# A change to a kernel

A Trainium2 kernel in Tile for eight cores. Each change is traced through the code before it is run; then its result is given, and at the end why.

## The inputs

From the reference program:

~~~python
kernel_name = 'mk_seq_postln_d1_jaxref_r8_444841'
~~~

The reference program's inputs, by name, type and shape, before any split over the cores:

~~~text
L0_attn_x: bfloat16 [4, 1024, 128]
L0_attn_log_A_diag: bfloat16 [128, 16]
L0_attn_B_w: bfloat16 [16, 128]
L0_attn_C_w: bfloat16 [128, 16]
L0_attn_D_vec: bfloat16 [128]
L0_ffn_ln1_w: bfloat16 [128]
L0_ffn_ln1_b: bfloat16 [128]
L0_ffn_ln2_w: bfloat16 [128]
L0_ffn_ln2_b: bfloat16 [128]
L0_ffn_conv_w: bfloat16 [128, 1, 3]
L0_ffn_attn_w: bfloat16 [128, 384]
L0_ffn_proj_w: bfloat16 [128, 128]
L0_ffn_router_w: bfloat16 [128, 4]
L0_ffn_expert_wv: bfloat16 [4, 128, 1024]
L0_ffn_expert_proj: bfloat16 [4, 512, 128]
~~~

## The kernel

This version passes the check below.

~~~python
import numpy as np
import concourse.bass as bass
import concourse.tile as tile
from concourse import mybir
F32 = mybir.dt.float32
BF = mybir.dt.bfloat16
ALU = mybir.AluOpType
ACTF = mybir.ActivationFunctionType
AX = mybir.AxisListType
EPS = 1e-5
FULL = 31.9
SHIFT = (14.0 * float(np.sqrt(8.0)), -34.0 * float(np.sqrt(8.0)))
S8 = float(1.0 / np.sqrt(8.0))
def input_shard_spec():
    return {"L0_attn_x": (("core_a", "core_b"), None, None)}
def _tables():
    p = np.arange(128)
    ident = np.eye(128, dtype=np.float32)
    l = np.arange(8)
    j = p // 16
    negpow = np.where(l[None] >= j[:, None], -(l[None] - j[:, None]), -1e30).astype(np.float32)
    wscale = -(7 - j)[:, None].astype(np.float32)
    d16 = (p[:, None] % 16 == np.arange(16)[None]).astype(np.float32)
    negl = -np.broadcast_to(l[None] + 1.0, (128, 8)).astype(np.float32)
    d8 = (p[:, None] // 16 == np.arange(8)[None]).astype(np.float32)
    cst = np.concatenate([negpow, wscale, d16, negl, d8], 1).astype(np.float32)
    inv = 1.0 / 10000.0 ** (np.arange(0, 8, 2, dtype=np.float64) / 8)
    inv = np.concatenate([inv, inv])
    def rope(t):
        fr = t[..., None] * inv
        return [np.cos(fr).reshape(128, -1), np.sin(fr).reshape(128, -1)]
    ck = rope(p[:, None] + 128 * np.arange(8)[None])
    u = np.arange(64)
    bd = (p[:, None] // 8 == np.arange(16)[None]) / 256.0
    dyn = []
    for par in (0, 1):
        msk = np.where(p[:, None] <= 2 * u[None] + par, 3e38, 0.0)
        dyn.append(np.concatenate([msk] + rope(256 * np.arange(4)[None] + 2 * p[:, None] + par) + ck
                                  + [bd, -1.42 - 0.3 * np.log(2.0 * p[:, None] + par + 1.0)], 1))
    return cst, np.stack(dyn).reshape(256, -1).astype(np.float32)
def body(tc, ins, outs, dbg=None):
    nc = tc.nc
    cst_np, dyn_np = _tables()
    V, A, G, T, S = nc.vector, nc.scalar, nc.gpsimd, nc.tensor, nc.sync
    x_in = ins["L0_attn_x"]
    out = outs[0]
    pid = nc.partition_id()
    par = pid % 2
    with (
        tc.tile_pool(name="cst", bufs=1) as cp,
        tc.tile_pool(name="work", bufs=2) as wp,
        tc.tile_pool(name="pt", bufs=6) as ppool,
        tc.tile_pool(name="big", bufs=2, space=bass.MemoryType.PSUM) as bigp,
        tc.tile_pool(name="acc", bufs=1, space=bass.MemoryType.PSUM) as accp,
        tc.tile_pool(name="mid", bufs=3, space=bass.MemoryType.PSUM) as midp,
    ):
        def sb(name, shape, dt=F32):
            return cp.tile(shape, dt, name=name)
        def big(name):
            return bigp.tile([128, 1024], F32, name=name, tag="big")
        def mid(name, dt=F32):
            return midp.tile([128, 512 if dt == F32 else 1024], dt, name=name, tag="mid")
        sched = tc.manual_schedule()
        sched.__enter__()
        dma = lambda q, dst, src: q.dma_start(out=dst, in_=src)
        xt = sb("xt", [128, 1024], BF)
        lA = sb("lA", [128, 16], BF)
        Cw = sb("Cw", [128, 16], BF)
        rows = sb("rows", [48, 128], BF)
        rows2 = sb("rows2", [3, 128], BF)
        cst = sb("cst", [128, cst_np.shape[1]])
        convw = sb("convw", [128, 3], BF)
        wqkv = sb("wqkv", [128, 384], BF)
        dyn = sb("dyn", [128, dyn_np.shape[1]])
        projw = sb("projw", [128, 128], BF)
        rtw = sb("rtw", [128, 4], BF)
        ln2wb = sb("ln2wb", [128, 256], BF)
        wv = sb("wv", [128, 4, 1024], BF)
        ep = sb("ep", [128, 4, 4, 128], BF)
        dyn_d = nc.inline_tensor(dyn_np, name="dyn_t")
        fold16 = lambda t: t.flatten().rearrange("(g r) -> g r", g=16)
        dma(S, xt[:], x_in[0].rearrange("(c l) d -> c (l d)", l=8))
        dma(A, lA[:], ins["L0_attn_log_A_diag"][:, :])
        dma(S, rows[0:16, :], ins["L0_attn_B_w"][:, :])
        dma(A, cst[:], nc.inline_tensor(cst_np, name="cst_t")[:, :])
        dma(S, rows[16:32, :], fold16(ins["L0_attn_log_A_diag"][:, :]))
        dma(S, rows[32:48, :], fold16(ins["L0_attn_C_w"][:, :]))
        dma(A, Cw[:], ins["L0_attn_C_w"][:, :])
        dma(S, rows2[0:1, :], ins["L0_attn_D_vec"][:].unsqueeze(0))
        dma(S, rows2[1:2, :], ins["L0_ffn_ln1_w"][:].unsqueeze(0))
        dma(S, rows2[2:3, :], ins["L0_ffn_ln1_b"][:].unsqueeze(0))
        dma(S, convw[:], ins["L0_ffn_conv_w"][:, 0, :])
        dma(S, wqkv[:], ins["L0_ffn_attn_w"][:, :])
        dma(S, dyn[:], dyn_d[bass.ds(par * 128, 128), :])
        dma(S, projw[:], ins["L0_ffn_proj_w"][:, :])
        dma(S, rtw[:], ins["L0_ffn_router_w"][:, :])
        dma(S, ln2wb[:, 0:128], ins["L0_ffn_ln2_w"][:].partition_broadcast(128))
        dma(S, ln2wb[:, 128:256], ins["L0_ffn_ln2_b"][:].partition_broadcast(128))
        ln2c = sb("ln2c", [128, 2], BF)
        dma(S, ln2c[:, 0:1], ins["L0_ffn_ln2_w"][:].unsqueeze(1))
        dma(S, ln2c[:, 1:2], ins["L0_ffn_ln2_b"][:].unsqueeze(1))
        dma(S, wv[:], ins["L0_ffn_expert_wv"][:, :, :].rearrange("e c f -> c e f"))
        for e in range(4):
            dma(S, ep[:, :, e, :], ins["L0_ffn_expert_proj"][e].rearrange("(t f) c -> f t c", t=4))
        o = [0]
        def take(n):
            r = cst[:, o[0]:o[0] + n]
            o[0] += n
            return r
        negpow, wscale, d16, negl, d8 = take(8), take(1), take(16), take(8), take(8)
        ident_t = sb("ident", [128, 128])
        ident = ident_t[:]
        G.memset(ident, 0.0)
        G.affine_select(out=ident, in_=ident, compare_op=ALU.not_equal, fill=1.0, base=0, pattern=[[-1, 128]], channel_multiplier=1)
        identb = sb("identb", [128, 128], BF)
        warm = sb("warm", [128, 512], BF)
        V.memset(warm[:], 0.0)
        Zb = sb("Zb", [128, 240], BF)
        V.memset(Zb[:], 0.0)
        Bz = sb("Bz", [128, 129])
        V.memset(Bz[:, 0:1], 0.0)
        dec = sb("dec", [128, 16, 128])
        V.memset(dec[:, :, 0:1], 0.0)
        hT = sb("hT", [128, 1026])
        V.memset(hT[:, 0:2], 0.0)
        Vst = sb("Vst", [128, 8, 16, 32], BF)
        V.memset(Vst[:, :, :, 16:32], 1.0)
        V.tensor_copy(out=identb[:], in_=ident)
        epsc = sb("epsc", [128, 2])
        G.memset(epsc[:, 0:1], -0.5)
        heat = accp.tile([128, 512], F32, name="heat", tag="O")
        def warmup(n, w=512, heat=heat):
            for _ in range(n):
                T.matmul(heat[:, 0:w], warm[:, 0:128], warm[:, 0:w], start=True, stop=True)
        warmup(5)
        rep = sb("rep", [128, 2, 8, 16], BF)
        V.tensor_copy(out=rep[:, 0], in_=lA[:].unsqueeze(1).to_broadcast([128, 8, 16]))
        G.tensor_copy(out=rep[:, 1], in_=Cw[:].unsqueeze(1).to_broadcast([128, 8, 16]))
        XT = sb("XT", [128, 8, 128], BF)
        ec_ps = mid("ec_ps", BF)
        xTv = [big("xT%d" % h)[:, 0:512].bitcast(BF) for h in range(2)]
        def xt_half(h):
            for l in range(4):
                T.transpose(xTv[h][:, l * 128:(l + 1) * 128], xt[:, (4 * h + l) * 128:(4 * h + l + 1) * 128], identb[:])
            V.tensor_copy(out=XT[:, 4 * h:4 * h + 4].rearrange("p a b -> p (a b)"), in_=xTv[h][:, 0:512])
        xt_half(0)
        warmup(1, 128)
        T.transpose(ec_ps[:, 0:128], rep[:, 0].rearrange("p a b -> p (a b)"), identb[:])
        xt_half(1)
        warmup(1, 256)
        pt_ps = mid("pt_ps", BF)
        T.transpose(pt_ps[:, 0:48], rows[:], identb[0:48, 0:48])
        ET = sb("ET", [128, 128])
        A.activation(ET[:], ec_ps[:, 0:128], ACTF.Exp)
        Gf = sb("Gf", [128, 128])
        A.activation(Gf[:], ET[:], ACTF.Exp, scale=wscale)
        W = sb("W", [128, 128, 16])
        def make_w(q):
            V.tensor_tensor(out=W[:, 32 * q:32 * q + 32], in0=Gf[:, 32 * q:32 * q + 32].unsqueeze(2).to_broadcast([128, 32, 16]),
                            in1=d16.unsqueeze(1).to_broadcast([128, 32, 16]), op=ALU.mult)
        V.tensor_copy(out=Zb[:, 112:128], in_=pt_ps[:, 0:16])
        make_w(0)
        P32 = sb("P32", [128, 32])
        A.copy(out=P32[:], in_=pt_ps[:, 16:48])
        E2 = sb("E2", [128, 16])
        A.activation(E2[:], P32[:, 0:16], ACTF.Exp)
        C2 = P32[:, 16:32]
        A8 = sb("A8", [128, 16])
        A.activation(A8[:], E2[:], ACTF.Exp, scale=-8.0)
        bt_ps = mid("bt_ps")
        warmup(1, 256)
        for j in range(8):
            T.matmul(bt_ps[:, 0:128], Zb[:, 112 - 16 * j:240 - 16 * j], XT[:, j], start=(j == 0), stop=(j == 7))
        warmup(1)
        def make_dec(q):
            A.copy(out=dec[:, 4 * q:4 * q + 4, 1:128], in_=A8[:, 4 * q:4 * q + 4].unsqueeze(2).to_broadcast([128, 4, 127]))
        A.copy(out=Bz[:, 1:129], in_=bt_ps[:, 0:128])
        Bt, Bs = Bz[:, 1:129], Bz[:, 0:128]
        make_dec(0)
        make_w(1)
        make_w(2)
        make_w(3)
        T.transpose(ec_ps[:, 128:256], rep[:, 1].rearrange("p a b -> p (a b)"), identb[:])
        T.transpose(pt_ps[:, 64:67], rows2[:], identb[0:3, 0:3])
        P3 = sb("P3", [128, 3])
        A.copy(out=P3[:], in_=pt_ps[:, 64:67])
        lw1, lb1 = P3[:, 1:2], P3[:, 2:3]
        CT = sb("CT", [128, 128])
        A.copy(out=CT[:], in_=ec_ps[:, 128:256])
        a2 = sb("a2", [128, 16, 8])
        G.tensor_tensor(out=a2[:], in0=E2[:].unsqueeze(2).to_broadcast([128, 16, 8]),
                        in1=negl.unsqueeze(1).to_broadcast([128, 16, 8]), op=ALU.mult)
        D1 = sb("D1", [128, 1])
        G.tensor_scalar(out=D1[:], in0=P3[:, 0:1], scalar1=1.0, scalar2=None, op0=ALU.add)
        dgf = sb("dgf", [128, 128])
        G.tensor_scalar(out=dgf[:], in0=ident, scalar1=D1[:], scalar2=None, op0=ALU.mult)
        dg = sb("dg", [128, 2, 128], BF)
        G.tensor_copy(out=dg[:, 0], in_=dgf[:])
        G.tensor_sub(out=dg[:, 1], in0=dgf[:], in1=dg[:, 0])
        A.activation(a2[:], a2[:], ACTF.Exp)
        G.tensor_tensor(out=a2[:], in0=a2[:], in1=C2.unsqueeze(2).to_broadcast([128, 16, 8]), op=ALU.mult)
        CA = sb("CA", [128, 16, 8, 8])
        def make_ca(h):
            G.tensor_tensor(out=CA[:, 8 * h:8 * h + 8].rearrange("p g l d -> p (g l) d"),
                            in0=a2[:, 8 * h:8 * h + 8].rearrange("p g l -> p (g l)").unsqueeze(2).to_broadcast([128, 64, 8]),
                            in1=d8.unsqueeze(1).to_broadcast([128, 64, 8]), op=ALU.mult)
        M = sb("M", [128, 8, 128])
        def make_m(l0):
            for l in range(l0, l0 + 4):
                A.activation(M[:, l], ET[:], ACTF.Exp, scale=negpow[:, l:l + 1])
            G.tensor_tensor(out=M[:, l0:l0 + 4], in0=M[:, l0:l0 + 4], in1=CT[:].unsqueeze(1).to_broadcast([128, 4, 128]), op=ALU.mult)
        make_dec(1)
        make_m(0)
        make_dec(2)
        make_ca(0)
        make_m(4)
        make_dec(3)
        make_ca(1)
        hc = sb("hc", [128, 1024])
        hcb = sb("hcb", [128, 2, 1024], BF)
        hcq = sb("hcq", [128, 4, 2, 128], BF)
        wkv = sb("wkv", [128, 384], BF)
        wq = sb("wq", [128, 256], BF)
        wq4 = wqkv[:].rearrange("d (k h t f) -> d k h t f", k=3, h=16, t=2)
        G.tensor_copy(out=wkv[:, 0:128], in_=wqkv[:, 128:256])
        G.tensor_copy(out=wkv[:, 256:384], in_=wqkv[:, 256:384])
        G.tensor_copy(out=wq[:, 0:128], in_=wqkv[:, 0:128])
        for k, dst in ((0, wq[:, 128:256]), (1, wkv[:, 128:256])):
            dv = dst.rearrange("d (h t f) -> d h t f", h=16, t=2)
            G.tensor_scalar(out=dv[:, :, 0, :], in0=wq4[:, k, :, 1, :], scalar1=-1.0, scalar2=None, op0=ALU.mult)
            G.tensor_copy(out=dv[:, :, 1, :], in_=wq4[:, k, :, 0, :])
        Kst = sb("Kst", [128, 4, 1024], BF)
        Qbd = sb("Qbd", [128, 4, 4, 4, 128], BF)
        XKs = []
        for i in range(2):
            XK = sb("XK%d" % i, [128, 3, 16, 32], BF)
            G.memset(XK[:, 0:2, :, 24:32], 1.0)
            G.memset(XK[:, 2, :, 24:32], 0.0)
            G.memset(XK[:, 2, :, 25], SHIFT[i])
            XKs.append(XK)
        Xm = sb("Xm", [128, 16, 32], BF)
        mq = sb("mq", [128, 2, 128])
        ones = sb("ones", [128, 128], BF)
        G.memset(ones[:], 1.0 / 256.0)
        convf = sb("convf", [128, 3])
        G.tensor_copy(out=convf[:], in_=convw[:])
        maskb = sb("maskb", [128, 128], BF)
        G.tensor_copy(out=maskb[:].rearrange("p (t u) -> p t u", t=2), in_=dyn[:, 0:64].unsqueeze(1).to_broadcast([128, 2, 64]))
        cosk, sink = dyn[:, 128:192], dyn[:, 192:256]
        bd16, cfew = dyn[:, 256:272], dyn[:, 272:273]
        GM = sb("GM", [128, 144], BF)
        ck4 = cosk.rearrange("p (t d) -> p t d", d=8)
        sk4 = sink.rearrange("p (t d) -> p t d", d=8)
        cq4 = dyn[:, 64:96].rearrange("p (a d) -> p a d", d=8)
        sq4 = dyn[:, 96:128].rearrange("p (a d) -> p a d", d=8)
        projf = sb("projf", [128, 128])
        G.tensor_copy(out=projf[:], in_=projw[:])
        rtf = sb("rtf", [128, 4])
        G.tensor_copy(out=rtf[:], in_=rtw[:])
        ln2cf = sb("ln2cf", [128, 2])
        G.tensor_copy(out=ln2cf[:], in_=ln2c[:])
        ln2f = sb("ln2f", [128, 256])
        G.tensor_copy(out=ln2f[:], in_=ln2wb[:])
        for a in range(4):
            G.memset(Qbd[:, a].rearrange("p m g k -> p (m g k)").bitcast(F32), 0.0)
        H = sb("H", [128, 16, 128])
        yb = [big("y%d" % b) for b in range(2)]
        yv = [yb[b][:, 0:512].rearrange("p (g l d) -> p g l d", g=8, l=8) for b in range(2)]
        M4 = M[:].rearrange("p l (g d) -> p g l d", d=8)
        U = []
        def ustep(q):
            U.append(mid("U%d" % q))
            for k in range(4):
                g = 4 * q + k
                T.matmul(U[q][:, k * 128:(k + 1) * 128], W[:, g * 8:(g + 1) * 8, :].rearrange("p a b -> p (a b)"), Bs, start=True, stop=True)
            V.tensor_tensor_scan(out=H[:, 4 * q:4 * q + 4].rearrange("p a b -> p (a b)"),
                                 data0=dec[:, 4 * q:4 * q + 4].rearrange("p a b -> p (a b)"),
                                 data1=U[q][:], initial=0.0, op0=ALU.mult, op1=ALU.add)
        def hca(q):
            for g in range(4 * q, 4 * q + 4):
                T.matmul(yb[g // 8][:, g % 8 * 64:g % 8 * 64 + 64], H[:, g], CA[:, g].rearrange("p l d -> p (l d)"), start=False, stop=False, skip_group_check=True)
        def skip(b):
            for l in range(8):
                for h in range(2):
                    T.matmul(yv[b][:, :, l, :], XT[:, l], dg[:, h, 64 * b:64 * b + 64], start=(l == 0 and h == 0), stop=False, skip_group_check=True)
        def inchunk(b):
            for l0 in (0, 4):
                T.matmul(yv[b][:, :, l0:l0 + 4, :], Bt, M4[:, 8 * b:8 * b + 8, l0:l0 + 4, :], start=False, stop=(l0 == 4), skip_group_check=True)
        ustep(0)
        ustep(1)
        ustep(2)
        ustep(3)
        skip(0)
        skip(1)
        hca(0)
        hca(1)
        inchunk(0)
        hca(2)
        hca(3)
        inchunk(1)
        warmup(15)
        st = sb("st", [128, 8, 2, 6])
        mv = sb("mv", [128, 8, 2])
        ysb = sb("ysb", [128, 16, 8, 8])
        tab = sb("tab", [128, 2])
        A.activation(tab[:, 0:1], epsc[:, 0:1], ACTF.Square)
        A.activation(tab[:, 1:2], tab[:, 0:1], ACTF.Sqrt)
        for l in range(8):
            V.bn_stats(out=st[:, l, 0], in_=yv[0][:, :, l, :])
        A.copy(out=ysb[:, 0:8].rearrange("p g l d -> p (g l d)"), in_=yb[0][:, 0:512])
        for l in range(8):
            V.bn_stats(out=st[:, l, 1], in_=yv[1][:, :, l, :])
        A.copy(out=ysb[:, 8:16].rearrange("p g l d -> p (g l d)"), in_=yb[1][:, 0:512])
        for l in range(8):
            V.bn_aggr(out=mv[:, l], in_=st[:, l])
        var = sb("var", [128, 2, 8])
        V.tensor_scalar(out=var[:, 0], in0=mv[:, :, 1], scalar1=1.0 + EPS, scalar2=EPS * EPS, op0=ALU.mult, op1=ALU.add)
        V.tensor_scalar(out=var[:, 1], in0=mv[:, :, 1], scalar1=EPS, scalar2=None, op0=ALU.add)
        r = sb("r", [128, 2, 8])
        A.activation(r[:], var[:], ACTF.Sqrt)
        V.reciprocal(out=r[:], in_=r[:])
        mr = sb("mr", [128, 2, 8])
        V.scalar_tensor_tensor(out=mr[:], in0=r[:], scalar=-1.0, in1=mv[:, :, 0].unsqueeze(1).to_broadcast([128, 2, 8]), op0=ALU.mult, op1=ALU.mult)
        h1 = sb("h1", [128, 8, 128])
        ysl = lambda l: ysb[:, :, l, :]
        hd8 = lambda ap: ap.rearrange("p (g d) -> p g d", d=8)
        for l in range(8):
            if l in (1, 4, 6):
                A.activation(hd8(h1[:, l]), ysl(l), ACTF.Identity, scale=r[:, 0, l:l + 1], bias=mr[:, 0, l:l + 1])
            else:
                V.tensor_scalar(out=hd8(h1[:, l]), in0=ysl(l), scalar1=mv[:, l, 0:1], scalar2=r[:, 0, l:l + 1], op0=ALU.subtract, op1=ALU.mult)
        A.activation(tab[:, 1:2], tab[:, 0:1], ACTF.Exp)
        tp = [big("tp%d" % h) for h in range(2)]
        for l in range(8):
            T.transpose(tp[l // 4][:, l % 4 * 128:l % 4 * 128 + 128], h1[:, l], ident)
        warmup(9)
        hTv = hT[:, 2:1026].rearrange("d (c l) -> d l c", l=8)
        def evac(a, h, eng):
            c = slice(32 * a, 32 * a + 32)
            dst, src = hTv[:, 4 * h:4 * h + 4, c], tp[h][:, 0:512].rearrange("d (l c) -> d l c", l=4)[:, :, c]
            if eng is V:
                V.tensor_scalar(out=dst, in0=src, scalar1=lw1, scalar2=lb1, op0=ALU.mult, op1=ALU.add)
            else:
                A.activation(dst, src, ACTF.Identity, scale=lw1, bias=lb1)
        x1 = sb("x1", [128, 8, 128])
        x1q = sb("x1q", [128, 4, 128])
        x1p = x1[:].rearrange("c (l p) d -> c l p d", p=2)
        def residual(ls):
            for l in ls:
                G.tensor_scalar(out=hd8(x1[:, l]), in0=ysl(l), scalar1=r[:, 1, l:l + 1], scalar2=mr[:, 1, l:l + 1], op0=ALU.mult, op1=ALU.add)
        def residual_out():
            for a in range(4):
                S.dma_start(out=x1q[:, a, :], in_=x1p[32 * a:32 * a + 32, :, bass.ds(par, 1), :])
        free = [3]
        def need(k):
            while free[0] < k:
                yield
            free[0] -= k
        hd = lambda ap: ap.rearrange("p (h d) -> p h d", d=8)
        bc = lambda ap: ap.unsqueeze(1).to_broadcast([128, 16, 8])
        class Prep:
            def __init__(self, a):
                self.a, self.s0, self.s1 = a, a * 256, a * 256 + 256
                self.XK = XKs[a % 2]
                self.XK2 = self.XK[:, 0:2].rearrange("p b h r -> p (b h) r")
            def wt(self, name, shape, dt=F32):
                return wp.tile(shape, dt, name="%s_%d" % (name, self.a), tag=name)
            def conv_dve(self):
                s0, s1 = self.s0, self.s1
                V.tensor_scalar(out=hc[:, s0:s1], in0=hT[:, s0:s1], scalar1=convf[:, 0:1], scalar2=None, op0=ALU.mult)
                for t in (1, 2):
                    V.scalar_tensor_tensor(out=hc[:, s0:s1], in0=hT[:, s0 + t:s1 + t], scalar=convf[:, t:t + 1], in1=hc[:, s0:s1], op0=ALU.mult, op1=ALU.add)
            def taps_act(self):
                s0, s1 = self.s0, self.s1
                self.tp = [hc[:, s0:s1], self.wt("tap1", [128, 256])[:], self.wt("tap2", [128, 256])[:]]
                for t in range(3):
                    A.activation(self.tp[t], hT[:, s0 + t:s1 + t], ACTF.Copy, scale=convf[:, t:t + 1])
            def taps_pool(self):
                s0, s1 = self.s0, self.s1
                self.tp = [hc[:, s0:s1], self.wt("tap1", [128, 256])[:], self.wt("tap2", [128, 256])[:]]
                for t in range(3):
                    G.tensor_tensor(out=self.tp[t], in0=hT[:, s0 + t:s1 + t], in1=convf[:, t:t + 1].to_broadcast([128, 256]), op=ALU.mult)
            def taps_sum(self):
                G.tensor_add(out=self.tp[0], in0=self.tp[0], in1=self.tp[1])
                G.tensor_add(out=self.tp[0], in0=self.tp[0], in1=self.tp[2])
            def hi(self, copy):
                copy(out=hcb[:, 0, self.s0:self.s1], in_=hc[:, self.s0:self.s1])
            def lo(self, eng):
                eng.tensor_sub(out=hcb[:, 1, self.s0:self.s1], in0=hc[:, self.s0:self.s1], in1=hcb[:, 0, self.s0:self.s1])
            def own(self, copy):
                copy(out=hcq[:, self.a], in_=hcb[:, :, self.s0:self.s1].rearrange("d e (r p) -> d e r p", p=2)[:, :, :, bass.ds(par, 1)])
            def project(self, KQ, ts=range(2)):
                self.KQ = KQ
                self.t1 = self.wt("t1", [128, 2, 16, 8])
                self.t2 = self.wt("t2", [128, 2, 16, 8])
                self.kf = self.wt("kf", [128, 3, 16, 8])
                self.u = [self.wt("u1", [128, 16, 8]), self.wt("u2", [128, 16, 8])]
                self.n2 = self.wt("n2", [128, 16])
                self.vv = [hd(KQ[b][:, 256:384]) for b in range(2)]
                for t in ts:
                    for e in range(2):
                        T.matmul(KQ[t][:, 0:384], hcb[:, e, self.s0 + t * 128:self.s0 + t * 128 + 128], wkv[:], start=(e == 0), stop=(e == 1))
                    for e in range(2):
                        T.matmul(KQ[t][:, 384:512], hcq[:, self.a, e], wq[:, t * 128:t * 128 + 128], start=(e == 0), stop=(e == 1), skip_group_check=True)
            def rope_k(self, b):
                a, KQ = self.a, self.KQ
                V.tensor_tensor(out=self.t1[:, b], in0=hd(KQ[b][:, 0:128]), in1=bc(ck4[:, 2 * a + b]), op=ALU.mult)
                V.tensor_tensor(out=self.t2[:, b], in0=hd(KQ[b][:, 128:256]), in1=bc(sk4[:, 2 * a + b]), op=ALU.mult)
            def rope_q(self, b):
                V.tensor_tensor(out=self.u[b][:], in0=hd(self.KQ[b][:, 384:512]), in1=bc((cq4, sq4)[b][:, self.a]), op=ALU.mult)
            def rope(self, b):
                self.rope_k(b)
                self.rope_q(b)
            def v_hi(self):
                for b in (1, 0):
                    A.copy(out=Vst[:, 2 * self.a + b, :, 0:8], in_=self.vv[b])
            def v_lo(self):
                for b in range(2):
                    V.tensor_sub(out=Vst[:, 2 * self.a + b, :, 8:16], in0=self.vv[b], in1=Vst[:, 2 * self.a + b, :, 0:8])
            def k_sum(self, eng):
                eng.tensor_add(out=self.kf[:, 0:2], in0=self.t1[:], in1=self.t2[:])
            def q_sum(self):
                G.tensor_add(out=self.kf[:, 2], in0=self.u[0][:], in1=self.u[1][:])
            def k_hi(self, copy):
                copy(out=self.XK2[:, :, 0:24].rearrange("p x (s d) -> p x s d", d=8)[:, :, 0:3:2],
                     in_=self.kf[:, 0:2].rearrange("p b h d -> p (b h) d").unsqueeze(2).to_broadcast([128, 32, 2, 8]))
            def k_lo(self, eng):
                eng.tensor_sub(out=self.XK2[:, :, 8:16], in0=self.kf[:, 0:2].rearrange("p b h d -> p (b h) d"), in1=self.XK2[:, :, 0:8])
            def q_hi(self):
                G.tensor_copy(out=self.XK[:, 2, :, 0:16].rearrange("p h (s d) -> p h s d", d=8), in_=self.kf[:, 2].unsqueeze(2).to_broadcast([128, 16, 2, 8]))
            def q_lo(self):
                G.tensor_sub(out=self.XK[:, 2, :, 16:24], in0=self.kf[:, 2], in1=self.XK[:, 2, :, 0:8])
            def q_turn(self, kp):
                self.kp = kp
                T.transpose(kp[:, 288:416], self.kf[:, 2].rearrange("p h d -> p (h d)"), ident)
                self.qT = self.wt("qT", [128, 128], BF)
            def q_turned(self, copy):
                copy(out=self.qT[:], in_=self.kp[:, 288:416])
            def moments(self):
                T.matmul(self.kp[:, 144:288], self.qT[:], GM[:], start=True, stop=True)
            def mean2(self):
                self.mu = self.kp[:, 272:288]
                self.mu2 = self.wt("mu2", [128, 16])
                A.activation(self.mu2[:], self.mu, ACTF.Square)
            def power(self):
                pr_ = self.wt("pr", [128, 16, 8])
                V.tensor_tensor(out=pr_[:], in0=hd(self.kp[:, 144:272]), in1=self.kf[:, 2], op=ALU.mult)
                V.tensor_reduce(out=self.n2[:], in_=pr_[:], axis=AX.X, op=ALU.add)
            def shift(self):
                V.tensor_sub(out=self.n2[:], in0=self.n2[:], in1=self.mu2[:])
                V.tensor_scalar(out=self.n2[:], in0=self.n2[:], scalar1=0.0, scalar2=None, op0=ALU.max)
                shi = self.wt("shi", [128, 16], mybir.dt.int32)
                V.tensor_scalar(out=shi[:], in0=self.n2[:].bitcast(mybir.dt.int32), scalar1=0.5, scalar2=float(0x1FBD1DF5), op0=ALU.mult, op1=ALU.add)
                V.scalar_tensor_tensor(out=self.XK[:, 2, :, 24], in0=shi[:].bitcast(F32), scalar=cfew if self.a == 0 else -2.8, in1=self.mu, op0=ALU.mult, op1=ALU.subtract)
            def k_turn(self, kt):
                self.kt = kt
                for m in range(4):
                    for b in range(2):
                        T.transpose(kt[:, m * 256 + b * 128:m * 256 + b * 128 + 128], self.XK[:, b, 4 * m:4 * m + 4, :].rearrange("p h r -> p (h r)"), identb[:])
            def k_stack(self, mh, copy):
                copy(out=Kst[:, mh:mh + 2, self.s0:self.s1], in_=self.kt[:, 256 * mh:256 * mh + 512].rearrange("p (m k) -> p m k", m=2))
            def q_stack_turn(self, qt):
                self.qt = qt
                for m in range(4):
                    T.transpose(qt[:, m * 128:m * 128 + 128], self.XK[:, 2, 4 * m:4 * m + 4, :].rearrange("p h r -> p (h r)"), identb[:])
            def q_stack(self, mh, copy):
                for g in range(4):
                    copy(out=Qbd[32 * g:32 * g + 32, self.a, mh:mh + 2, g], in_=self.qt[32 * g:32 * g + 32, 128 * mh:128 * mh + 256].rearrange("p (m k) -> p m k", m=2))
            def q_blocks(self):
                qs = self.wt("qs", [128, 512], BF)
                V.tensor_copy(out=qs[:], in_=self.qt[:, 0:512])
                for g in range(4):
                    V.tensor_copy(out=Qbd[32 * g:32 * g + 32, self.a, :, g], in_=qs[32 * g:32 * g + 32, :].rearrange("p (m k) -> p m k", m=4))
        def gram(p, kp):
            kb = sb("kb", [128, 2, 128], BF)
            V.tensor_copy(out=kb[:], in_=p.kf[:, 0:2].rearrange("p b h d -> p b (h d)"))
            warmup(2)
            for b in range(2):
                T.matmul(kp[:, 0:128], kb[:, b], kb[:, b], start=(b == 0), stop=(b == 1))
            for b in range(2):
                T.matmul(kp[:, 128:129], kb[:, b], p.XK[:, b, 0, 24:25], start=(b == 0), stop=(b == 1))
        def gram_mask(kp):
            V.tensor_tensor(out=hd(GM[:, 0:128]), in0=hd(kp[:, 0:128]), in1=bd16.unsqueeze(2).to_broadcast([128, 16, 8]), op=ALU.mult)
            V.tensor_scalar(out=GM[:, 128:144], in0=bd16, scalar1=kp[:, 128:129], scalar2=None, op0=ALU.mult)
        def prep_first():
            p, q, n2, n3 = [Prep(a) for a in range(4)]
            evac(0, 0, V)
            evac(0, 1, V)
            p.conv_dve()
            p.hi(V.tensor_copy)
            p.lo(V)
            p.own(V.tensor_copy)
            evac(1, 0, A)
            evac(1, 1, A)
            q.taps_act()
            for a in (2, 3):
                for h in range(2):
                    evac(a, h, A)
            residual(range(0, 6))
            q.taps_sum()
            p.project([mid("KQ0_0"), mid("KQ0_1")])
            p.rope(0)
            p.v_hi()
            p.rope(1)
            q.hi(A.copy)
            p.k_sum(V)
            p.q_sum()
            kp = mid("kp0")
            gram(p, kp)
            p.k_hi(A.copy)
            p.q_hi()
            p.q_turn(kp)
            p.q_turned(A.copy)
            q.lo(G)
            p.q_lo()
            p.k_lo(V)
            gram_mask(kp)
            q.own(V.tensor_copy)
            n2.taps_act()
            p.k_turn(big("kt0")[:, 0:512].bitcast(BF))
            p.moments()
            kq1 = big("KQ1")
            q.project([kq1[:, 0:512], kq1[:, 512:1024]])
            p.mean2()
            p.power()
            p.v_lo()
            p.k_stack(0, A.copy)
            p.k_stack(2, A.copy)
            q.v_hi()
            p.shift()
            p.q_stack_turn(mid("qt0", BF))
            residual(range(6, 8))
            residual_out()
            n2.taps_sum()
            n2.hi(G.tensor_copy)
            n2.lo(G)
            n2.own(G.tensor_copy)
            n3.taps_act()
            q.rope(0)
            p.q_stack(0, V.tensor_copy)
            p.q_stack(2, A.copy)
            st = [{"a": 0, "banks": b} for b in steps(0)]
            phase(st[0])
            q.rope_q(1)
            q.q_sum()
            q.rope_k(1)
            q.k_sum(G)
            q.v_lo()
            q.q_turn(mid("kp1"))
            q.q_turned(V.tensor_copy)
            phase(st[1])
            q.k_hi(A.copy)
            q.q_hi()
            q.k_lo(G)
            q.q_lo()
            q.moments()
            q.mean2()
            q.power()
            phase(st[2])
            q.shift()
            q.k_turn(mid("kt1", BF))
            phase(None)
            qt1 = mid("qt1", BF)
            q.q_stack_turn(qt1)
            KQ2 = [mid("KQ2_%d" % t) for t in range(2)]
            n2.project(KQ2, [0])
            n3.taps_sum()
            n3.hi(G.tensor_copy)
            n3.lo(G)
            n3.own(G.tensor_copy)
            q.k_stack(0, A.copy)
            q.k_stack(2, A.copy)
            n2.project(KQ2, [1])
            q.q_stack(0, V.tensor_copy)
            q.q_stack(2, V.tensor_copy)
            phase({"a": 1, "banks": steps(1)[0]})
            G.memset(n2.XK[:, 2, :, 25], SHIFT[1])
            n2.rope_q(0)
            n2.rope_q(1)
            n2.q_sum()
            n2.q_turn(mid("kp2"))
            n2.rope_k(0)
            n2.rope_k(1)
            n2.k_sum(G)
            n2.q_turned(V.tensor_copy)
            n2.v_hi()
            n2.v_lo()
            free[0] -= 1
            return n2, n3
        def finish(p):
            p.mean2()
            p.power()
            p.shift()
            free[0] += 1
            yield
            yield from need(1)
            p.k_turn(mid("kt%d" % p.a, BF))
            yield
            for mh in (0, 2):
                p.k_stack(mh, A.copy if p.a == 2 else V.tensor_copy)
            free[0] += 1
            yield from need(1)
            p.q_stack_turn(mid("qt%d" % p.a, BF))
            yield
            if p.a == 2:
                p.q_stack(0, V.tensor_copy)
                p.q_stack(2, V.tensor_copy)
            else:
                p.q_blocks()
            free[0] += 1
        def prep(p):
            a = p.a
            if a == 3:
                yield from need(2)
                p.project([mid("KQ%d_%d" % (a, t)) for t in range(2)])
                yield
                p.rope(0)
                p.rope(1)
                p.v_hi()
                p.v_lo()
                free[0] += 2
                p.k_sum(G)
                p.q_sum()
                yield
            if a == 3:
                yield from need(1)
                p.q_turn(mid("kp%d" % a))
                p.q_turned(V.tensor_copy)
            p.q_hi()
            p.k_hi(G.tensor_copy)
            p.q_lo()
            p.k_lo(G)
            yield
            p.moments()
            yield
            yield from finish(p)
        ob = sb("ob", [128, 4, 128], BF)
        rls = sb("rls", [128, 4, 16])
        okf = sb("okf", [128, 64])
        okb = sb("okb", [128, 64], BF)
        oks = sb("oks", [128, 1])
        flag = sb("flag", [128, 1], BF)
        flags = sb("flags", [128, 8, 1], BF)
        unsafe = sb("unsafe", [1, 1], mybir.dt.int32)
        ev = sb("ev", [128, 4, 8, 128], BF)
        ev2 = sb("ev2", [128, 4, 8, 128], BF)
        ov = out[:, :, :].rearrange("b (a q p) d -> a q b (p d)", a=4, p=2)
        def check_sums(cnt):
            rf = rls[:].rearrange("p a h -> p (a h)")
            G.tensor_scalar(out=okf[:], in0=rf, scalar1=1e-30, scalar2=None, op0=ALU.is_ge)
            G.tensor_scalar(out=okb[:], in0=rf, scalar1=1e30, scalar2=None, op0=ALU.is_le)
            G.tensor_tensor(out=okb[:], in0=okb[:], in1=okf[:], op=ALU.mult)
            yield
            T.matmul(cnt[:, 0:64], ones[:], okb[:], start=True, stop=True)
            yield
            V.tensor_reduce(out=oks[:], in_=cnt[:, 0:64], axis=AX.X, op=ALU.add)
            V.tensor_scalar(out=flag[:], in0=oks[:], scalar1=FULL, scalar2=None, op0=ALU.is_lt)
            yield
        def share(cc, n, dst, src, repeat):
            cc.remote_dma_broadcast_einops(dst, src, remote_sem=cc.sems[n], repeat=repeat)
            cc.wait_inc(cc.sems[n], 16, acquire=[dst])
        def send(cc, a, dst):
            share(cc, a, dst[:, a:a + 1], ob[:, a:a + 1], "R q a d -> S q a R d")
            for i, q in enumerate((S, A) if a >= 2 else (S,)):
                n = 4 if a < 2 else 2
                q.dma_start(out=ov[a][:, n * i:n * i + n], in_=dst[:, a, 2 * n * i:2 * n * i + 2 * n].rearrange("q (b p) d -> q b (p d)", p=2))
        def true_max(a):
            n = 256 * (a + 1)
            mx = wp.tile([128, 16], F32, name="tm%d" % a, tag="tm")
            for h in range(16):
                m, g = h // 4, h % 4
                sp = big("tm%d_%d" % (a, h))
                for k0 in range(0, n, 512):
                    k1 = min(n, k0 + 512)
                    T.matmul(sp[:, k0:k1], Qbd[32 * g:32 * g + 32, a, m, g], Kst[32 * g:32 * g + 32, m, k0:k1], start=True, stop=True)
                V.tensor_tensor(out=sp[:, n - 256:n], in0=sp[:, n - 256:n], in1=mq[:].rearrange("p i k -> p (i k)"), op=ALU.min)
                V.tensor_reduce(out=mx[:, h:h + 1], in_=sp[:, 0:n], axis=AX.X, op=ALU.max)
            V.tensor_scalar(out=Xm[:, :, 26], in0=mx[:], scalar1=-1.0, scalar2=None, op0=ALU.mult)
            V.scalar_tensor_tensor(out=Xm[:, :, 27], in0=mx[:], scalar=-1.0, in1=Xm[:, :, 26], op0=ALU.mult, op1=ALU.subtract)
            qt = mid("tq%d" % a, BF)[:, 0:512]
            for m in range(4):
                T.transpose(qt[:, m * 128:m * 128 + 128], Xm[:, 4 * m:4 * m + 4, :].rearrange("p h r -> p (h r)"), identb[:])
            for g in range(4):
                qv = Qbd[32 * g:32 * g + 32, a, :, g]
                V.tensor_tensor(out=qv, in0=qv, in1=qt[32 * g:32 * g + 32].rearrange("p (m k) -> p m k", m=4), op=ALU.add)
        def true_max_masks():
            V.memset(Xm[:], 0.0)
            V.memset(mq[:, 0], 3e38)
            V.memset(mq[:, 1], -3e38)
            mt = mid("mt", BF)
            T.transpose(mt[:, 0:128], maskb[:], identb[:])
            for i in range(2):
                rows_ = slice(64 * i, 64 * i + 64)
                V.tensor_scalar(out=mq[rows_, i], in0=mt[rows_, 0:128], scalar1=1.5e38, scalar2=2.0, op0=ALU.subtract, op1=ALU.mult)
        def rstd(dst, var):
            V.tensor_scalar(out=dst, in0=var, scalar1=EPS, scalar2=None, op0=ALU.add)
            G.tensor_tensor(out=dst, in0=dst, in1=epsc[:, 0:1], op=ALU.pow)
        def layer_stats(src, nm):
            s6 = wp.tile([128, 6], F32, name="s6" + nm, tag="s6")
            m2 = wp.tile([128, 2], F32, name="m2" + nm, tag="m2")
            rs = wp.tile([128, 1], F32, name="rs" + nm, tag="rs")
            V.bn_stats(out=s6[:], in_=src)
            V.bn_aggr(out=m2[:], in_=s6[:])
            rstd(rs[:], m2[:, 1:2])
            return m2[:, 0:1], rs[:]
        accs, left, got = {}, {}, {}
        def pv(st):
            a, P, banks = st["a"], st["P"], st["banks"]
            fresh = a not in accs
            if fresh:
                accs[a] = accp.tile([128, 512], F32, name="O%d" % a, tag="O")
                left[a] = 16 * (2 * a + 2)
            O = accs[a]
            for b in range(2):
                for m, i, q0, col in banks[b]:
                    w = 128 - q0
                    for g in range(4):
                        h, c = 4 * m + g, col + g * w
                        left[a] -= 1
                        T.matmul(O[q0:128, h * 32:h * 32 + 32], P[:, b, c:c + w], Vst[:, i, h, :],
                                 start=fresh, stop=left[a] == 0, skip_group_check=True)
                        fresh = False
            if left[a] == 0:
                got[a] = norm(a, O)
        def qk(st):
            a, banks = st["a"], st["banks"]
            sp = st["sp"] = big("s%d_%s" % (a, "_".join(str(t) for t in banks[0][0])))
            for b in range(2):
                for m, i, q0, col in banks[b]:
                    w = 128 - q0
                    c0 = b * 512 + col
                    T.matmul(sp[:, c0:c0 + 4 * w].rearrange("p (g k) -> p g k", g=4), Kst[:, m, i * 128:(i + 1) * 128],
                             Qbd[:, a, m, :, q0:128], start=True, stop=True)
        def expo(st):
            a, banks = st["a"], st["banks"]
            sp = st["sp"]
            if st.get("redo"):
                diag(sp[:], st)
            P = st["P"] = ppool.tile([128, 2, 512], BF, name="P%d_%s" % (a, "_".join(str(t) for t in banks[0][0])), tag="P")
            A.activation(P[:].rearrange("p b k -> p (b k)"), sp[:], ACTF.Exp, scale=S8)
        def diag(v, st):
            m, i, q0, col = st["banks"][0][0]
            if i >= 2 * st["a"]:
                w = 128 - q0
                ap = v.rearrange("p (n k) -> p n k", k=w)[:, :, 0:64]
                V.tensor_tensor(out=ap, in0=ap, in1=maskb[:, 0:64].unsqueeze(1).to_broadcast([128, 1024 // w, 64]), op=ALU.min)
        def msk(st):
            diag(st["P"][:].rearrange("p b k -> p (b k)"), st)
        pipe = []
        def phase(new):
            pipe.append(new)
            for fn, st in zip((qk, expo, msk, pv), pipe[::-1]):
                if st is not None:
                    fn(st)
            del pipe[:-3]
        def steps(a):
            d = 2 * a
            out = [[[(m, d, 0, 0)], [(m + 1, d, 0, 0)]] for m in (0, 2)]
            out.append([[(m, d + 1, 64, 0), (m + 1, d + 1, 64, 256)] for m in (0, 2)])
            for m in range(4):
                out += [[[(m, i, 0, 0)], [(m, i + 1, 0, 0)]] for i in range(0, d, 2)]
            return out
        def attn(a):
            for banks in steps(a):
                step(a, banks)
        def norm(a, O):
            O3 = O[:].rearrange("p (h e) -> p h e", e=32)
            rl = rls[:, a]
            V.reciprocal(out=rl, in_=O3[:, :, 16])
            ys = wp.tile([128, 16, 8], F32, name="ys%d" % a, tag="ys")
            V.tensor_reduce(out=ys[:], in_=O3[:, :, 0:16].rearrange("p h (t d) -> p h d t", t=2), axis=AX.X, op=ALU.add)
            V.tensor_tensor(out=ys[:], in0=ys[:], in1=rl.unsqueeze(2).to_broadcast([128, 16, 8]), op=ALU.mult)
            if dbg: dbg("ys%d" % a, ys[:].rearrange("p h d -> p (h d)"))
            return ys
        held = [True]
        def tail(a):
            while a not in got:
                yield
            ys = got[a]
            last = a == 3
            E = V if last else G
            def wt(name, shape, dt=F32):
                return wp.tile(shape, dt, name="%s_%d" % (name, a), tag=name)
            yield from need(1)
            t0 = mid("t0_%d" % a)
            T.transpose(t0[:, 0:128], ys[:].rearrange("p h d -> p (h d)"), ident)
            yield "T0"
            yT = wt("yT", [128, 128])
            V.tensor_copy(out=yT[:], in_=t0[:, 0:128])
            yield "yT"
            T.matmul(t0[:, 128:256], yT[:], projf[:], start=True, stop=True)
            yield "proj"
            x2 = wt("x2", [128, 128])
            V.tensor_add(out=x2[:], in0=t0[:, 128:256], in1=x1q[:, a])
            free[0] += 1
            if dbg: dbg("x2_%d" % a, x2[:])
            mu, rs = layer_stats(x2[:], "a%d" % a)
            yield "x2"
            xs = wt("xs", [128, 128])
            if not last:
                G.tensor_add(out=xs[:], in0=x2[:], in1=x1q[:, a])
            yield
            z = wt("z", [128, 128])
            V.tensor_scalar(out=z[:], in0=x2[:], scalar1=mu, scalar2=rs, op0=ALU.subtract, op1=ALU.mult)
            h2 = wt("h2", [128, 128])
            h2b = wt("h2b", [128, 128], BF)
            G.tensor_mul(out=h2[:], in0=z[:], in1=ln2f[:, 0:128])
            G.tensor_add(out=h2b[:], in0=h2[:], in1=ln2f[:, 128:256])
            if last:
                G.tensor_add(out=xs[:], in0=x2[:], in1=x1q[:, a])
            yield "z"
            yield from need(1)
            t1 = mid("t1_%d" % a)
            T.transpose(t1[:, 0:128], z[:], ident)
            yield "Tz"
            hTt = wt("hTt", [128, 128])
            V.tensor_scalar(out=hTt[:], in0=t1[:, 0:128], scalar1=ln2cf[:, 0:1], scalar2=ln2cf[:, 1:2], op0=ALU.mult, op1=ALU.add)
            yield "hT"
            T.matmul(t1[:, 128:132], hTt[:], rtf[:], start=True, stop=True)
            yield "rt"
            mx = wt("mx", [128, 1])
            V.tensor_reduce(out=mx[:], in_=t1[:, 128:132], axis=AX.X, op=ALU.max)
            mk = wt("mk", [128, 4])
            V.tensor_scalar(out=mk[:], in0=t1[:, 128:132], scalar1=mx[:], scalar2=None, op0=ALU.is_ge)
            free[0] += 1
            hb4 = wt("hb4", [128, 4, 128], BF)
            for e in range(4):
                if last and e % 2:
                    A.activation(hb4[:, e], h2b[:], ACTF.Copy, scale=mk[:, e:e + 1])
                else:
                    V.tensor_scalar(out=hb4[:, e], in0=h2b[:], scalar1=mk[:, e:e + 1], scalar2=None, op0=ALU.mult)
            yield "mk"
            yield from need(1)
            hm_ps = mid("hm%d" % a, BF)
            for e in (0, 2, 1, 3):
                T.transpose(hm_ps[:, e * 128:(e + 1) * 128], hb4[:, e], identb[:])
            yield "hmT"
            hm = wt("hms", [128, 4, 128], BF)
            V.tensor_copy(out=hm[:].rearrange("p e t -> p (e t)"), in_=hm_ps[:, 0:512])
            free[0] += 1
            yield "hm"
            while a == 2 and held:
                yield
            th = wt("th", [128, 512])
            gs = wt("gs", [128, 512])
            ac = wt("ac", [128, 4, 128], BF)
            acf = ac[:].rearrange("p f t -> p (f t)")
            n = 2 if last else 1
            w = 512 // n
            if last:
                g_ps = [big("g%d_%d" % (a, k)) for k in range(2)]
                yield from need(2)
                v_ps = [mid("v%d_%d" % (a, k)) for k in range(2)]
            elif a == 2:
                g_ps, v_ps = [big("g%d" % a)], [big("v%d" % a)]
            else:
                yield from need(2)
                g_ps, v_ps = [mid("g%d" % a)], [mid("v%d" % a)]
            for part in range(2):
                for ft in range(4):
                    f0 = part * 512 + ft * 128
                    dst = (g_ps, v_ps)[part][ft * 128 // w][:, ft * 128 % w:ft * 128 % w + 128]
                    for e in range(4):
                        T.matmul(dst, wv[:, e, f0:f0 + 128], hm[:, e], start=(e == 0), stop=(e == 3))
                    if ft % 2 == 1:
                        yield "gv"[part] + str(ft // 2)
                        if part == 0 and (last or ft == 3):
                            k = ft * 128 // w
                            A.activation(th[:, k * w:k * w + w], g_ps[k][:, 0:w], ACTF.Tanh, scale=0.5)
                            yield "~th%d" % k
                if part == 0:
                    for k in range(n):
                        V.scalar_tensor_tensor(out=gs[:, k * w:k * w + w], in0=th[:, k * w:k * w + w], scalar=1.0, in1=g_ps[k][:, 0:w], op0=ALU.add, op1=ALU.mult)
                    yield "~gs"
            for k in range(n):
                V.scalar_tensor_tensor(out=acf[:, k * w:k * w + w], in0=gs[:, k * w:k * w + w], scalar=0.5, in1=v_ps[k][:, 0:w], op0=ALU.mult, op1=ALU.mult)
            if a != 2:
                free[0] += 2
            yield "ac"
            yield
            if last:
                yield from need(1)
                po = [mid("po%d_0" % a)[:, 0:256], big("po%d_1" % a)[:, 0:256]]
            else:
                yield from need(2)
                po = [mid("po%d_%d" % (a, i))[:, 0:256] for i in range(2)]
            for i in range(2):
                for ft in range(4):
                    T.matmul(po[i], ac[:, ft], ep[:, ft, 2 * i:2 * i + 2].rearrange("p e c -> p (e c)"), start=(ft == 0), stop=(ft == 3))
                yield "~po%d" % i
            yield
            for e in range(4):
                pe_ = po[e // 2][:, e % 2 * 128:e % 2 * 128 + 128]
                if a == 2:
                    sel = wp.tile([128, 128], F32, name="sel%d" % e, tag="sel%d" % e)
                    A.activation(sel[:], pe_, ACTF.Copy, scale=mk[:, e:e + 1])
                    G.tensor_add(out=xs[:], in0=xs[:], in1=sel[:])
                else:
                    V.scalar_tensor_tensor(out=xs[:], in0=pe_, scalar=mk[:, e:e + 1], in1=xs[:], op0=ALU.mult, op1=ALU.add)
                if e % 2:
                    yield "~sel%d" % (e // 2)
            free[0] += 1 if last else 2
            mu, rs = layer_stats(xs[:], "b%d" % a)
            yield "st"
            yield
            V.tensor_scalar(out=ob[:, a], in0=xs[:], scalar1=mu, scalar2=rs, op0=ALU.subtract, op1=ALU.mult)
            yield "~ob"
        def advance(gens, times=1):
            for _ in range(times):
                for g in list(gens):
                    if next(g, "end") == "end":
                        gens.remove(g)
        if True:
            n2, n3 = prep_first()
            pr = [None, None, prep(n2), prep(n3)]
            sched.__exit__(None, None, None)
            gone = set()
            cx = tc.collective(replica_groups=[list(range(8))], shared_outs=[ev[:], flags[:]], sems=5)
            cc = cx.__enter__()
            def tail_send(a):
                yield from tail(a)
                send(cc, a, ev)
            tl = [tail_send(a) for a in range(4)]
            plan = [[], [pr[2]] * 3, [tl[0], pr[3], tl[1]], [tl[0], tl[1], tl[2]]]
            def turn(g):
                while True:
                    at = next(g, "end")
                    if not (at or "").startswith("~"):
                        return at
            def work(gens):
                for g in list(gens):
                    if g in gone or turn(g) == "end":
                        gone.add(g)
                        gens.remove(g)
            for a in range(1, 4):
                while pr[a] is not None and pr[a] not in gone:
                    work([pr[a]])
                bg = list(plan[a])
                for banks in steps(a)[a == 1:]:
                    phase({"a": a, "banks": banks})
                    work(bg)
            for _ in range(40):
                work(bg)
            held.clear()
            two, three = tl[2], tl[3]
            def run(g, *to):
                for label in to:
                    for _ in range(50):
                        if next(g, label) == label:
                            break
                    else:
                        raise AssertionError(label)
            with tc.manual_schedule():
                phase(None)
                phase(None)
                run(two, "g0")
                phase(None)
                run(two, "g1")
                cnt = accp.tile([128, 512], F32, name="cnt", tag="O")
                check = check_sums(cnt)
                heat_up = lambda n: warmup(n, 448, cnt[:, 64:512])
                next(check)
                run(three, "T0")
                heat_up(1)
                run(two, "~th0")
                run(three, "yT")
                run(two, "~gs")
                run(three, "proj")
                run(two, "v0", "v1")
                next(check)
                run(three, "x2")
                run(two, "ac")
                heat_up(2)
                run(three, "z", "Tz")
                next(check)
                run(three, "hT")
                share(cc, 4, flags[:], flag[:], "R q f -> S q R f")
                run(two, "~po0")
                run(three, "rt")
                run(two, "~po1", "~sel0")
                heat_up(2)
                run(three, "mk")
                run(two, "~sel1")
                run(three, "hmT")
                heat_up(1)
                run(three, "hm")
                run(two, "st")
                run(three, "g0", "~th0", "g1", "~th1", "~gs", "v0", "v1", "ac")
                run(two, "end")
                V.tensor_reduce(out=unsafe[:], in_=flags[0:1, :, 0], axis=AX.X, op=ALU.max)
                run(three, "end")
            cx.__exit__(None, None, None)
            bad = nc.values_load(unsafe[0:1, 0:1], min_val=0, max_val=1)
            with tc.If(bad > 0):
                accs.clear(), left.clear(), got.clear(), pipe.clear()
                true_max_masks()
                for a in range(4):
                    true_max(a)
                    for banks in steps(a):
                        phase({"a": a, "banks": banks, "redo": True})
                    for _ in range(3):
                        phase(None)
                    for _ in tail(a):
                        pass
                with tc.collective(replica_groups=[list(range(8))], shared_outs=[ev2[:]], sems=4) as c2:
                    for a in range(4):
                        send(c2, a, ev2)
def kernel(tc, ins, outs):
    body(tc, ins, outs)
~~~

## The check

Each version is built for the chip and then run in the instruction-level simulator with its race detector on. The run must end, and the outputs must be finite and agree with the reference within bounds. A version can fail by a data race, a semaphore race, a deadlock, NaN or inf, wrong values, a read of memory that it has not written, or a refusal by the build. The simulator fills memory that was never written with NaN and refuses most reads of bytes that still belong to an earlier tile. Tile gives a tile its slot at its first write; tiles of one tag take their slots in the order in which the code first writes them, while other ready work may be reordered; a deadlock over slots is found when the kernel is built.

## Change 1, to the kernel above

~~~diff
--- before.py
+++ after.py
@@ -780,7 +780,7 @@
             last = a == 3
             E = V if last else G
             def wt(name, shape, dt=F32):
-                return wp.tile(shape, dt, name="%s_%d" % (name, a), tag=name)
+                return wp.tile(shape, dt, name="%s_%d" % (name, a), tag=name, bufs=3 if name in ("xs", "mk", "ac") else 2)
             yield from need(1)
             t0 = mid("t0_%d" % a)
             T.transpose(t0[:, 0:128], ys[:].rearrange("p h d -> p (h d)"), ident)
@@ -877,6 +877,8 @@
             if a != 2:
                 free[0] += 2
             yield "ac"
+            while a == 1 and held:
+                yield
             yield
             if last:
                 yield from need(1)
@@ -891,7 +893,7 @@
             yield
             for e in range(4):
                 pe_ = po[e // 2][:, e % 2 * 128:e % 2 * 128 + 128]
-                if a == 2:
+                if a in (1, 2):
                     sel = wp.tile([128, 128], F32, name="sel%d" % e, tag="sel%d" % e)
                     A.activation(sel[:], pe_, ACTF.Copy, scale=mk[:, e:e + 1])
                     G.tensor_add(out=xs[:], in0=xs[:], in1=sel[:])
@@ -942,7 +944,7 @@
             for _ in range(40):
                 work(bg)
             held.clear()
-            two, three = tl[2], tl[3]
+            one, two, three = tl[1], tl[2], tl[3]
             def run(g, *to):
                 for label in to:
                     for _ in range(50):
@@ -958,6 +960,7 @@
                 run(two, "g1")
                 cnt = accp.tile([128, 512], F32, name="cnt", tag="O")
                 check = check_sums(cnt)
+                run(one, "~po0", "~po1", "~sel0", "~sel1")
                 heat_up = lambda n: warmup(n, 448, cnt[:, 64:512])
                 next(check)
                 run(three, "T0")
@@ -974,6 +977,7 @@
                 run(three, "z", "Tz")
                 next(check)
                 run(three, "hT")
+                run(one, "st")
                 share(cc, 4, flags[:], flag[:], "R q f -> S q R f")
                 run(two, "~po0")
                 run(three, "rt")
@@ -984,6 +988,7 @@
                 run(three, "hmT")
                 heat_up(1)
                 run(three, "hm")
+                run(one, "end")
                 run(two, "st")
                 run(three, "g0", "~th0", "g1", "~th1", "~gs", "v0", "v1", "ac")
                 run(two, "end")
~~~

### Trace

1. Hunks in order.
 - `wt` gains `bufs=3 if name in ("xs", "mk", "ac") else 2`: three `work` tags get a third slot.
 - After `yield "ac"`, `while a == 1 and held` parks tail 1.
 - `a in (1, 2)` moves tail 1's selection to the scalar engine and GpSimd, using tags `sel0..sel3`.
 - `one` is bound to `tl[1]`.
 - `run(one, "~po0", "~po1", "~sel0", "~sel1")` follows `cnt`; `run(one, "st")` follows `run(three, "hT")`; `run(one, "end")` precedes `run(two, "st")`.

2. Does the new tile storage fit? Per partition, in bytes padded to 32:
 - `cst` pool: 152,160, with `Qbd` 16,384, `ev` plus `ev2` 16,384, and `wv`, `dec`, `Vst`, `W`, `Kst`, `H` 8,192 each.
 - `work` before: prep tags 17,280, statistics, `tm` and `ys` 1,344, tail tags with `sel` 25,216, together 43,840.
 - `pt`: 6 × 2,048 = 12,288.
 
 The sum is 208,288. Growth is 512 + 32 + 1,024 = 1,568, giving 209,856. The Trainium skill gives about 208 KiB usable after descriptor scratch, 212,992 bytes. About 3.1 KB remains; any further hidden reservation is not printed.

3. Does the hold spin or lose the generator? `held = [True]` is true through the unrolled phases and the 40 `work(bg)` turns. Tail 1 yields None, so `turn` returns and `gone` does not gain it. `held.clear()` precedes the manual block. At the hold, tail 1 has already executed `free[0] += 2`, so tails 0 and 2 and prep 3 are not starved. Tail 2 stops at its own hold after returning its `hm` bank. The count entering the manual block is therefore 3.

4. Can `need` run out inside `run`, whose limit is 50? By hand:
 - `run(one, "~po0")`: 3 to 1. At `"~sel1"` the generator is paused before its `free[0] += 1 if last else 2`.
 - three `T0`: 1 to 0; `x2`: 0 to 1; `Tz`: 1 to 0.
 - one `st`: 0 to 2.
 - two `~po0`: 2 to 0. Without that earlier `run(one, "st")` the count would be 0 here; its placement closes the question.
 - three `mk`: 1; `hmT`: 0; `hm`: 1.
 - two `st`: 3; three takes 2 at `g0` onward, returns them at `ac`; its final `need(1)` succeeds.

5. Do physical `mid` banks match that count? `po1_0`, `po1_1` and `t0_3` fill three slots. `t1_3` comes next; the `po1` reads in the `sel` activations and `t0_3`'s read in `x2` are all issued earlier. `po2_0` and `po2_1` follow the end of those accesses. `hm3` follows `t1_3`'s last read in `mk`. Every slot request finds earlier releases in program order, so no cycle forms.

6. Which `work` tiles now outlive a rotation? `xs_1` is read by the `ob` write in `run(one, "end")`, while `xs_3` is first written at three's `z`, earlier. With two slots that order would wait on itself. With three, `xs_3` takes `xs_0`'s slot, and `xs_0` is finished. `mk_1` ends at `~sel1` before `mk_3`; `ac_1` ends at `~po1` before `ac_2`. Each `sel` tag has two slots for tails 1 and 2.

7. Statistics tags `s6`, `m2`, `rs` keep two slots. First writes run a3, b1, b2, b3. a3 is consumed at three's `z`, before b1. b1 is consumed by `run(one, "end")`, before `run(two, "st")` writes b2 and before b3. That order closes the two-slot question.

8. Operands: the scalar engine reads `po` in PSUM and writes SBUF `sel`; GpSimd adds only SBUF `xs` and `sel`, so the Trainium skill's ban on GpSimd touching PSUM is kept. Arithmetic stays `xs + mk*po` in fp32. `mk_1` and `xs_1` were written in tail 1 earlier.

9. Sends: the order becomes 0, 4, 1, 2, 3. Each uses its own `cc.sems[n]`, its own `ev` slice, and the same order on all cores. The output DMA on the sync queue reads `dst[:, 1]` after `wait_inc(..., acquire=[dst])`. `run(one, "end")` executes before `cx.__exit__`. How `wait_inc` is lowered is not shown.

10. In the redo branch `held` is empty, so tail 1 is not parked; four sequential tails rotate normally.

11. No step reached a fault. The riskiest access is `xs_3`'s first write while `xs_1` is live; `bufs=3` for `xs` closes it. Remaining doubt is the 3 KB of space and the unseen collective lowering. The forecast is that the version passes.

Verdict before the run: it passes the check (chance of passing: 81 in 100).

### Result

The version passed the check.

## Why change 1 passed

A near version deadlocked:

~~~text
concourse.bass_interp.DeadlockException: Deadlock detected!
Tile xs_3_1708 (needed by I-1715, InstTensorTensor from kernel.py::810) is waiting for a slot of tag 'xs' of pool 'work' (bufs=2); all of that tag's slots are held by xs_1_1125, xs_2_1415.
If the tiles on a line above must be live at the same time, raise bufs= for their tag or give some of them another tag.
Core 0, ins I-1728, InstTensorTensor from kernel.py::697 deadlocked waiting for instruction I-1715, InstTensorTensor from kernel.py::810 to start in instruction I-1728
[cut]
~~~

From that version to this one:

~~~diff
--- before.py
+++ after.py
@@ -781,5 +781,5 @@
             E = V if last else G
             def wt(name, shape, dt=F32):
-                return wp.tile(shape, dt, name="%s_%d" % (name, a), tag=name)
+                return wp.tile(shape, dt, name="%s_%d" % (name, a), tag=name, bufs=3 if name in ("xs", "mk", "ac") else 2)
             yield from need(1)
             t0 = mid("t0_%d" % a)
~~~

The easiest place to break is tag `xs`. Tail 1 is now parked at `while a == 1 and held`, so `xs_1` stays live until its last read, the `ob` write issued by `run(one, "end")`. Before that, `run(three, "z", "Tz")` issues tail 3's first write of `xs`, the GpSimd add `G.tensor_add(out=xs[:], in0=x2[:], in1=x1q[:, a])`. `xs_2` is live as well. The rule, from the message and the Tile description, is that a tile's first write waits for a slot of its tag; three live tiles need three.

The near version had two slots, and its message says so: `xs_3` waits while the slots are "held by xs_1_1125, xs_2_1415". I-1728, an `InstTensorTensor`, waits for I-1715 to start. Counted from the line numbers in the diff headers, `kernel.py::697` is the `pow` of `rstd`, and the first one issued on GpSimd behind that add is for tail 1's final statistics. `ob` needs that result, and only `ob` frees `xs_1`, so the cycle closes.

The only difference is `bufs=3 if name in ("xs", "mk", "ac") else 2`. With three slots `xs_3` takes the one of the finished `xs_0`. In the kernel before the change tail 1 was not parked, and `xs_1` ended before tail 3 began.

By program order two slots suffice for `mk` and `ac`: `mk_1` and `ac_1` end by `~sel1` and `~po1`. That variant was not run.

On a chip. No chip run of this version is shown, and a pass in the simulator leaves that open.

The trace in hindsight. One detail of step 9 is false: send 4 is the `share` of `flags` and uses no `ev` slice, which does not change the outcome. The other steps hold. Step 6 decided it: `xs_1` is read in `run(one, "end")` after `xs_3` is first written, and the third slot lets `xs_3` use `xs_0`'s. It did not spell out the GpSimd queue order that closes the cycle. Recounted, step 2's total is 152,160 + 43,840 + 12,288 = 208,288, plus 1,568 = 209,856, which leaves about 3,000 below about 208 KiB. Step 4's count also holds: 3, 1, 0, 1, 0, 2, 0, 1, 0, 1, 3. The pass settles, for the build and simulator, the space doubt of step 2 and the collective doubt of step 9, which rested on lowering that is not printed. Step 10's redo branch may not have been taken, so its run in the simulator stays unproved.

To carry over. When a change parks one of several generators that share a rotating tag, count the tiles of that tag live at the next first write, and check whether the last read that frees the oldest needs an instruction queued behind that write.
